# A change to a kernel

A Trainium2 kernel in Tile for eight cores. Each change is traced through the code before it is run; then its result is given, and at the end why.

## The inputs

From the reference program:

~~~python
kernel_name = 'mk_vit_tower_d1_tok_img512_r4_0a3ec5'
~~~

The reference program's inputs, by name, type and shape, before any split over the cores:

~~~text
x: bfloat16 [64, 3, 224, 224]
L0_tok_w: bfloat16 [128, 768]
L0_tok_b: bfloat16 [128]
L0_attn_Wq: bfloat16 [512, 128]
L0_attn_Wkv: bfloat16 [1024, 128]
L0_attn_Wo: bfloat16 [128, 512]
L0_ffn_router_w: bfloat16 [11, 128]
L0_ffn_W1: bfloat16 [6, 128, 341]
L0_ffn_b1: bfloat16 [6, 341]
L0_ffn_W2: bfloat16 [6, 341, 128]
L0_ffn_b2: bfloat16 [6, 128]
~~~

## The kernel

This version passes the check below.

~~~python
from contextlib import ExitStack
import concourse.bass as bass
import concourse.tile as tile
from concourse import mybir
BF = mybir.dt.bfloat16
F32 = mybir.dt.float32
I32 = mybir.dt.int32
ET = mybir.EngineType
U32 = mybir.dt.uint32
AF = mybir.ActivationFunctionType
OP = mybir.AluOpType
AX = mybir.AxisListType
PARTS = [(6,), (5, 1), (4, 2), (4, 1, 1), (3, 3), (3, 2, 1), (3, 1, 1, 1), (2, 2, 2),
         (2, 2, 1, 1), (2, 1, 1, 1, 1), (1, 1, 1, 1, 1, 1)]
ORDER = [0, 1, 2, 3, 4, 5, 7, 8, 6, 9, 10, 11, 12]
PIECES = {
    0: [(0, 0, 4, lambda h: 4 * h, lambda h: 0), (1, 0, 4, lambda h: 4 * h + 2, lambda h: 0)],
    1: [(0, 4, 2, lambda h: 4 * h, lambda h: 4), (1, 4, 2, lambda h: 4 * h + 2, lambda h: 4),
        (0, 6, 2, lambda h: 4 * h + 1, lambda h: 0), (1, 6, 1, lambda h: 3, lambda h: 3),
        (1, 7, 1, lambda h: 3, lambda h: 4 * h)],
    2: [(0, 8, 1, lambda h: 4 * h, lambda h: 6), (1, 8, 1, lambda h: 4 * h + 2, lambda h: 6),
        (0, 9, 4, lambda h: 4 * h + 1, lambda h: 2), (1, 11, 1, lambda h: 4 * h + 1, lambda h: 6),
        (1, 9, 2, lambda h: 3, lambda h: 4 * h + 1)],
    3: [],
}
GROUP = [list(range(8))]
def input_shard_spec():
    return {"x": (None, None, "core_a", "core_b")}
def kernel(tc, ins, outs):
    nc = tc.nc
    ins = {k: v[:] for k, v in ins.items()}
    x = ins["x"]
    out = outs[0][:]
    es = ExitStack()
    def bc(ap, dim, n):
        shp = list(ap.shape)
        shp[dim] = n
        return ap.broadcast_to(shp)
    def after(inst, gate):
        tc.add_manual_dep(inst.ins, gate.ins.name,
                          mybir.DependencyInfo(mybir.DependencyClass.NoSync, mybir.DependencyReason.DATA),
                          reason="one table load")
    with es:
        con = es.enter_context(tc.sbuf_pool(name="con", bufs=1))
        wk = es.enter_context(tc.sbuf_pool(name="wk", bufs=2))
        big = es.enter_context(tc.psum_pool(name="big", bufs=3))
        sm = es.enter_context(tc.psum_pool(name="sm", bufs=2))
        pid = nc.sync.partition_id()
        hb = pid % 2
        xs = con.tile([128, 2, 64, 112], BF, name="xs")
        nc.scalar.preload_act_table_set("natural_log_exp_and_others")
        wt = con.tile([128, 1024], BF, name="wt")
        nc.scalar.dma_start(out=wt[:, 0:768], in_=ins["L0_tok_w"])
        def load_row(c, hf, s, r):
            p0 = hf * 64 + c * 16
            nc.sync.dma_start(out=xs[p0:p0 + 16, s],
                              in_=x[:, c, bass.ds(hb * 64 + r * 16, 16), :].rearrange("b h w -> h b w"))
        for c in range(3):
            load_row(c, 0, 0, 0)
            load_row(c, 0, 1, 2)
        bt = con.tile([128, 128], BF, name="bt")
        nc.scalar.dma_start(out=bt[:], in_=bc(ins["L0_tok_b"].unsqueeze(0), 0, 128))
        wq = con.tile([128, 4, 128], BF, name="wq")
        nc.sync.dma_start(out=wq[:], in_=ins["L0_attn_Wq"].rearrange("(c p) d -> p c d", p=128))
        wkv = con.tile([128, 8, 128], BF, name="wkv")
        nc.sync.dma_start(out=wkv[:], in_=ins["L0_attn_Wkv"].rearrange("(c p) d -> p c d", p=128))
        for c in range(3):
            load_row(c, 1, 0, 1)
        for c in range(3):
            p0 = 64 + c * 16
            nc.sync.dma_start(out=xs[p0:p0 + 16, 1, :, 0:16],
                              in_=x[:, c, 48:64, 48:64].rearrange("b h w -> h b w"))
            nc.sync.dma_start(out=xs[p0:p0 + 16, 1, :, 16:64],
                              in_=x[:, c, 48:64, bass.ds(hb * 64, 48)].rearrange("b h w -> h b w"))
        wo = con.tile([128, 512], BF, name="wo")
        nc.sync.dma_start(out=wo[:], in_=ins["L0_attn_Wo"])
        rw = con.tile([16, 128], BF, name="rw")
        nc.sync.dma_start(out=rw[0:11], in_=ins["L0_ffn_router_w"])
        w1s, w2s, b1s = [], [], []
        SLOT = {0: [(0, 0)], 1: [(0, 1)], 2: [(0, 2), (1, 3)], 3: [(1, 4)], 4: [(1, 5)],
                5: [(1, 6), (2, 7)], 6: [(2, 8)], 7: [(2, 9)]}
        for g in range(2):
            b1r = con.tile([8, 128], BF, name=f"b1r_{g}")
            fb = ins["L0_ffn_b1"][3 * g:3 * g + 3].rearrange("e f -> (e f)")
            nc.vector.memset(b1r[:], 0.0)
            nc.sync.dma_start(out=b1r[0:7], in_=fb[0:896].rearrange("(t p) -> t p", p=128))
            nc.sync.dma_start(out=b1r[7:8, 0:127], in_=fb[896:1023].unsqueeze(0))
            b1s.append(b1r)
        b2b = con.tile([128, 6, 128], BF, name="b2b")
        for g in range(2):
            w1 = con.tile([128, 1024], BF, name=f"w1_{g}")
            nc.vector.memset(w1[:, 1023:1024], 0.0)
            nc.sync.dma_start(out=w1[:, 0:1023].rearrange("p (e f) -> p e f", e=3),
                              in_=ins["L0_ffn_W1"][3 * g:3 * g + 3].rearrange("e d f -> d e f"))
            w2 = con.tile([128, 10, 128], BF, name=f"w2_{g}")
            nc.vector.memset(w2[:, 2:4], 0.0)
            nc.vector.memset(w2[:, 6:8], 0.0)
            nc.vector.memset(w2[:, 9], 0.0)
            f2 = ins["L0_ffn_W2"][3 * g:3 * g + 3].rearrange("e f d -> (e f) d")
            nc.sync.dma_start(out=w2[:, 0:2], in_=f2[0:256].rearrange("(t p) d -> p t d", p=128))
            nc.sync.dma_start(out=w2[0:85, 2], in_=f2[256:341])
            nc.sync.dma_start(out=w2[85:128, 3], in_=f2[341:384])
            nc.sync.dma_start(out=w2[:, 4:6], in_=f2[384:640].rearrange("(t p) d -> p t d", p=128))
            nc.sync.dma_start(out=w2[0:42, 6], in_=f2[640:682])
            nc.sync.dma_start(out=w2[42:128, 7], in_=f2[682:768])
            nc.sync.dma_start(out=w2[:, 8], in_=f2[768:896])
            nc.sync.dma_start(out=w2[0:127, 9], in_=f2[896:1023])
            if g == 0:
                nc.sync.dma_start(out=b2b[:], in_=bc(ins["L0_ffn_b2"].unsqueeze(0), 0, 128))
            w1s.append(w1)
            w2s.append(w2)
        ident = con.tile([128, 128], BF, name="ident")
        nc.gpsimd.memset(ident[:], 0.0)
        nc.gpsimd.affine_select(out=ident[:], in_=ident[:], pattern=[[-1, 128]], compare_op=OP.not_equal,
                                fill=1.0, base=0, channel_multiplier=1)
        nc.vector.memset(wt[:, 768:1024], 0.0)
        mask = con.tile([128, 2, 64], BF, name="mask")
        nc.gpsimd.memset(mask[:], 0.0)
        for tr in range(2):
            sg = 1 if tr else -1
            for X in range(2):
                v = mask[X * 64:X * 64 + 64, tr]
                nc.gpsimd.affine_select(out=v, in_=v, pattern=[[sg, 64]], compare_op=OP.is_ge,
                                        fill=-8.0e6, base=0, channel_multiplier=-sg)
        sel = con.tile([128, 8, 64], BF, name="sel")
        for X in range(2):
            nc.vector.tensor_copy(
                out=sel[X * 64:X * 64 + 64],
                in_=bc(ident[X * 64:X * 64 + 64, X * 64:X * 64 + 8].unsqueeze(2), 2, 64))
        pw = con.tile([128, 11, 6], F32, name="pw")
        nc.vector.memset(pw[:], 0.0)
        for i, p in enumerate(PARTS):
            j = 0
            while j < len(p):
                k = j
                while k < len(p) and p[k] == p[j]:
                    k += 1
                nc.vector.memset(pw[:, i, j:k], p[j] / 6.0)
                j = k
        iota = con.tile([128, 11], F32, name="iota")
        nc.gpsimd.iota(iota[:], pattern=[[1, 11]], base=0, channel_multiplier=0,
                       allow_small_or_imprecise_dtypes=True)
        onesb = con.tile([128, 1], BF, name="onesb")
        nc.vector.memset(onesb[:], 1.0)
        epsb = con.tile([128, 1], F32, name="epsb")
        nc.vector.memset(epsb[:], 1e-5)
        mpads = []
        for i in range(2):
            mp = con.tile([128, 128], BF, name=f"mpad{i}")
            nc.vector.memset(mp[:], 0.0)
            mpads.append(mp)
        vs = con.tile([128, 13, 8, 65], BF, name="vs")
        nc.vector.memset(vs[:, :, :, 64:65], 1.0)
        wtT = con.tile([128, 16, 128], BF, name="wtT")
        pt = big.tile([128, 2048], BF, name="pt", tag="big")
        for pwi in range(16):
            ap = wt[:].rearrange("p (c h w) -> p (c h) w", c=4, h=16)[:, :, pwi]
            for hf in range(2):
                nc.tensor.transpose(pt[hf * 64:hf * 64 + 64, pwi * 128:(pwi + 1) * 128], ap, ident[:])
        wtTf = wtT[:].rearrange("p a b -> p (a b)")
        nc.vector.tensor_copy(out=wtTf[:, 0:1024], in_=pt[:, 0:1024])
        nc.scalar.copy(out=wtTf[:, 1024:2048], in_=pt[:, 1024:2048])
        qkvT = con.tile([128, 12, 128], BF, name="qkvT")
        pt2 = big.tile([128, 2048], BF, name="pt2", tag="big")
        for c in range(12):
            s_ = wq[:, c] if c < 4 else wkv[:, c - 4]
            nc.tensor.transpose(pt2[:, c * 128:(c + 1) * 128], s_, ident[:])
        nc.vector.tensor_copy(out=qkvT[:].rearrange("p a b -> p (a b)"), in_=pt2[:, 0:1536])
        woT = con.tile([128, 4, 128], BF, name="woT")
        rwT = con.tile([128, 2, 16], BF, name="rwT")
        b1T = con.tile([128, 2, 8], F32, name="b1T")
        pt3 = big.tile([128, 2048], BF, name="pt3", tag="big")
        for c in range(4):
            nc.tensor.transpose(pt3[:, c * 128:(c + 1) * 128], wo[:, c * 128:(c + 1) * 128], ident[:])
        nc.tensor.transpose(pt3[:, 512:523], rw[0:11, :], ident[0:11, 0:11])
        for g in range(2):
            nc.tensor.transpose(pt3[:, 528 + 8 * g:536 + 8 * g], b1s[g][:], ident[0:8, 0:8])
        nc.vector.tensor_copy(out=woT[:].rearrange("p a b -> p (a b)"), in_=pt3[:, 0:512])
        nc.vector.tensor_copy(out=rwT[:, 0, 0:11], in_=pt3[:, 512:523])
        nc.vector.tensor_scalar(out=rwT[:, 1, 0:11], in0=pt3[:, 512:523], scalar1=0.5, scalar2=None, op0=OP.mult)
        nc.vector.tensor_copy(out=b1T[:].rearrange("p a b -> p (a b)"), in_=pt3[:, 528:544])
        hs = con.tile([128, 13, 128], F32, name="hs")
        yT = con.tile([128, 1664], BF, name="yT")
        qT = con.tile([128, 4, 1600], BF, name="qT")
        kT = con.tile([128, 4, 1600], BF, name="kT")
        h2 = con.tile([128, 13, 128], F32, name="h2")
        y2T = con.tile([128, 1664], BF, name="y2T")
        chunks = [(0, 4), (4, 8), (8, 12), (12, 13)]
        def npart(pos):
            return 64 if pos == 12 else 128
        gates = []
        def layernorm_T(src, dstT, p0, p1, nm):
            n = p1 - p0
            P = npart(p0)
            st = wk.tile([128, 4, 6], F32, name="st" + nm)
            mv = wk.tile([128, 4, 2], F32, name="mv" + nm)
            for i in range(n):
                nc.vector.bn_stats(out=st[0:P, i], in_=src[0:P, p0 + i])
                nc.vector.bn_aggr(out=mv[0:P, i], in_=st[0:P, i])
            rs = wk.tile([128, 4], F32, name="rs" + nm)
            nc.scalar.activation(rs[0:P, 0:n], mv[0:P, 0:n, 1], AF.Ln, bias=epsb[0:P])
            gates.append(nc.scalar.activation(rs[0:P, 0:n], rs[0:P, 0:n], AF.Exp, scale=-0.5))
            ps = sm.tile([128, 512], BF, name="lnps", tag="sm")
            for i in range(n):
                yb = wk.tile([128, 128], BF, name="yb" + nm, bufs=4)
                nc.gpsimd.tensor_scalar(out=yb[0:P], in0=src[0:P, p0 + i], scalar1=mv[0:P, i, 0:1],
                                        scalar2=rs[0:P, i:i + 1], op0=OP.subtract, op1=OP.mult)
                nc.tensor.transpose(ps[:, i * 128:i * 128 + P], yb[0:P], ident[0:P, 0:P])
            w = n * 128 if P == 128 else 64
            nc.scalar.copy(out=dstT[:, p0 * 128:p0 * 128 + w], in_=ps[:, 0:w])
        def tok_lhs(t, pwi):
            hf = 0 if t < 7 else 64
            xv = xs[hf:hf + 48]
            xm = xv.rearrange("p s b w -> p (s b) w")
            if t <= 10:
                return [(0, 128, xm[:, :, (t % 7) * 16 + pwi])]
            if t == 11:
                return [(0, 64, xm[:, 0:64, 64 + pwi]), (64, 64, xm[:, 0:64, 96 + pwi])]
            return [(0, 64, xm[:, 0:64, 80 + pwi])]
        def embed(p0, p1):
            AB = big.tile([128, 2, 4, 128], F32, name="emb", tag="big")
            place = {}
            cnt = [0, 0]
            for pos in range(p0, p1):
                hfi = 0 if ORDER[pos] < 7 else 1
                place[pos] = (hfi, cnt[hfi])
                cnt[hfi] += 1
            for j in range(4):
                todo = [pos for pos in range(p0, p1) if place[pos][1] == j]
                for pwi in range(16):
                    for pos in todo:
                        t = ORDER[pos]
                        hfi, k = place[pos]
                        for o0, m, lh in tok_lhs(t, pwi):
                            nc.tensor.matmul(AB[o0:o0 + m, hfi, k], lhsT=lh,
                                             rhs=wtT[hfi * 64:hfi * 64 + 48, pwi], start=(pwi == 0), stop=(pwi == 15))
            P = npart(p0)
            q0 = p0
            for hfi in range(2):
                n = cnt[hfi]
                if n:
                    nc.vector.tensor_tensor(out=hs[0:P, q0:q0 + n], in0=AB[0:P, hfi, 0:n],
                                            in1=bc(bt[0:P].unsqueeze(1), 1, n), op=OP.add)
                q0 += n
        def qkv(ci):
            p0, p1 = chunks[ci]
            c0 = p0 * 128
            w = 64 if p0 == 12 else (p1 - p0) * 128
            for i, (dst, b0) in enumerate(((qT, 0), (kT, 4))):
                for cc in range(2):
                    ps = big.tile([128, 2, 512], F32, name="qkps", tag="big")
                    for j in range(2):
                        nc.tensor.matmul(ps[:, j, 0:w], lhsT=qkvT[:, b0 + cc * 2 + j], rhs=yT[:, c0:c0 + w],
                                         start=True, stop=True)
                    nc.scalar.copy(out=dst[:, cc * 2:cc * 2 + 2, c0:c0 + w], in_=ps[:, :, 0:w])
            for pos in range(p0, p1):
                P = npart(pos)
                ps = sm.tile([128, 512], F32, name="vps", tag="sm")
                nc.tensor.matmul(ps[0:P], lhsT=yT[:, pos * 128:pos * 128 + P],
                                 rhs=qkvT[:, 8:12].rearrange("p a b -> p (a b)"), start=True, stop=True)
                eng = nc.vector.tensor_copy if pos % 2 == 0 else nc.scalar.copy
                eng(out=vs[0:P, pos, :, 0:64], in_=ps[0:P].rearrange("p (h d) -> p h d", h=8))
        def attention(gi):
            poss = [2 * gi, 2 * gi + 1] if gi < 6 else [12]
            nt = len(poss)
            Xs = [0, 1] if gi < 6 else [0]
            P = 64 * len(Xs)
            def masks(dst, tr):
                for pi in range(2):
                    for X in Xs:
                        nc.tensor.matmul(dst[X * 64:X * 64 + 64, pi, 0:nt].rearrange("p a b c -> p (a b) c"),
                                         lhsT=ident[pi * 64:pi * 64 + 64, pi * 64:pi * 64 + 64],
                                         rhs=bc(mask[pi * 64:pi * 64 + 64, tr].unsqueeze(1), 1, nt * 4),
                                         start=True, stop=False)
            def prod(dst, a, b, fin):
                for ti, pos in enumerate(poss):
                    for c in range(4):
                        for X in Xs:
                            for pi in range(2):
                                cols = slice(pos * 128 + X * 64, pos * 128 + X * 64 + 64)
                                nc.tensor.matmul(dst[X * 64:X * 64 + 64, pi, ti, c],
                                                 lhsT=a[pi * 64:pi * 64 + 64, c, cols],
                                                 rhs=b[pi * 64:pi * 64 + 64, c, cols], start=False,
                                                 stop=(fin and ti == nt - 1 and c == 3))
            S = big.tile([128, 2, 2, 4, 64], F32, name="S", tag="big")
            masks(S, 0)
            prod(S, qT, kT, True)
            mp = mpads[gi % 2]
            nc.vector.tensor_reduce(out=mp[0:P].rearrange("p (a b) -> p a b", a=2)[:, :, 0:nt * 4],
                                    in_=S[0:P, :, 0:nt].rearrange("p a b c d -> p a (b c) d"),
                                    axis=AX.X, op=OP.max, negate=True)
            ST = big.tile([128, 2, 2, 4, 64], F32, name="ST", tag="big")
            masks(ST, 1)
            prod(ST, kT, qT, False)
            mps = sm.tile([128, 128], BF, name="mps", tag="sm")
            nc.tensor.transpose(mps[:, 0:P], mp[0:P], ident[0:P, 0:P])
            mT = wk.tile([128, 128], BF, name="mT")
            nc.vector.tensor_copy(out=mT[:, 0:P], in_=mps[:, 0:P])
            for ti, pos in enumerate(poss):
                for c in range(4):
                    for X in Xs:
                        for pi in range(2):
                            nc.tensor.matmul(ST[X * 64:X * 64 + 64, pi, ti, c],
                                             lhsT=sel[pi * 64:pi * 64 + 64, ti * 4 + c],
                                             rhs=mT[pi * 64:pi * 64 + 64, X * 64:X * 64 + 64],
                                             start=False, stop=(ti == nt - 1 and c == 3))
            PT = wk.tile([128, 2, 2, 4, 64], BF, name="PT")
            gates.append(nc.scalar.activation(PT[0:P, :, 0:nt].rearrange("p a b c d -> p a (b c) d"),
                                              ST[0:P, :, 0:nt].rearrange("p a b c d -> p a (b c) d"),
                                              AF.Exp, scale=0.125))
            for ti, pos in enumerate(poss):
                O = big.tile([128, 2, 512], F32, name="O", tag="big")
                def pv(X, pi):
                    for c in range(4):
                        yield (O[X * 64:X * 64 + 64, pi, c * 65:c * 65 + 65], PT[X * 64:X * 64 + 64, pi, ti, c],
                               vs[X * 64:X * 64 + 64, pos, 2 * c + pi])
                seq = []
                if len(Xs) == 2:
                    for a, b in zip(pv(0, 0), pv(1, 1)):
                        seq += [a, b]
                    for a, b in zip(pv(1, 0), pv(0, 1)):
                        seq += [a, b]
                else:
                    seq = list(pv(0, 0)) + list(pv(0, 1))
                for o_, l_, r_ in seq:
                    nc.tensor.matmul(o_, lhsT=l_, rhs=r_, start=True, stop=True)
                Ov = O[0:P, :, 0:260].rearrange("p a (c e) -> p a c e", e=65)
                rz = wk.tile([128, 2, 4], F32, name="rz")
                nc.vector.reciprocal(out=rz[0:P], in_=Ov[:, :, :, 64])
                on = wk.tile([128, 4, 2, 64], BF, name="on")
                nc.vector.tensor_tensor(out=on[0:P].rearrange("p c a d -> p a c d"), in0=Ov[:, :, :, 0:64],
                                        in1=bc(rz[0:P].unsqueeze(3), 3, 64), op=OP.mult)
                ops = sm.tile([128, 512], BF, name="ops", tag="sm")
                for c in range(4):
                    nc.tensor.transpose(ops[:, c * 128:c * 128 + P], on[0:P, c].rearrange("p a d -> p (a d)"),
                                        ident[0:P, 0:P])
                oT = wk.tile([128, 4, 128], BF, name="oT")
                nc.scalar.copy(out=oT[:, :, 0:P], in_=ops[:].rearrange("p (c t) -> p c t", c=4)[:, :, 0:P])
                at = sm.tile([128, 128], F32, name="at", tag="sm")
                for c in range(4):
                    nc.tensor.matmul(at[0:P], lhsT=oT[:, c, 0:P], rhs=woT[:, c], start=(c == 0), stop=(c == 3))
                nc.vector.tensor_tensor(out=h2[0:P, pos], in0=at[0:P], in1=hs[0:P, pos], op=OP.add)
        lg4 = con.tile([128, 4, 16], F32, name="lg4")
        nc.vector.memset(lg4[:], 0.0)
        def logits(ci):
            p0, p1 = chunks[ci]
            lgp = sm.tile([128, 16], F32, name="lgp", tag="sm")
            items = [(pos, X) for pos in range(p0, p1) for X in range(npart(pos) // 64)]
            for n, (pos, X) in enumerate(items):
                shared = ORDER[pos] == 7 and X == 1
                c0 = pos * 128 + X * 64
                for dup in range(2):
                    nc.tensor.matmul(lgp[dup * 64:dup * 64 + 64, 0:11], lhsT=y2T[:, c0:c0 + 64],
                                     rhs=rwT[:, 1 if shared else 0, 0:11], start=(n == 0), stop=(n == len(items) - 1))
            nc.vector.tensor_copy(out=lg4[:, ci, 0:11], in_=lgp[:, 0:11])
        def E(ci):
            embed(*chunks[ci])
            layernorm_T(hs, yT, *chunks[ci], "a")
        def A(*gs):
            for g in gs:
                attention(g)
        def L(ci):
            layernorm_T(h2, y2T, *chunks[ci], "b")
            logits(ci)
        E(0)
        qkv(0)
        A(0)
        E(1)
        A(1)
        L(0)
        qkv(1)
        A(2)
        E(3)
        E(2)
        A(3)
        L(1)
        qkv(3)
        qkv(2)
        A(6, 4, 5)
        L(3)
        L(2)
        lg = con.tile([128, 16], F32, name="lg")
        nc.vector.tensor_reduce(out=lg[:], in_=lg4[:].rearrange("p c f -> p f c"), axis=AX.X, op=OP.add)
        lga = con.tile([128, 8, 16], F32, name="lga")
        with tc.collective(replica_groups=GROUP, shared_outs=[lga[:]], sems=1) as cc:
            (recv,) = cc.sems
            inc = cc.remote_dma_broadcast_einops(lga[:], lg[:], remote_sem=recv, repeat="R p f -> S p R f")
            cc.wait_inc(recv, inc, acquire=[lga[:]])
        ls = con.tile([128, 16], F32, name="ls")
        nc.vector.tensor_reduce(out=ls[:], in_=lga[:].rearrange("p r f -> p f r"), axis=AX.X, op=OP.add)
        nc.vector.tensor_scalar(out=ls[:], in0=ls[:], scalar1=1.0 / 196.0, scalar2=None, op0=OP.mult)
        m8 = con.tile([128, 8], F32, name="m8")
        i8 = con.tile([128, 8], U32, name="i8")
        nc.vector.max(out=m8[:], in_=ls[:, 0:11])
        nc.vector.max_index(out=i8[:], in_max=m8[:], in_values=ls[:, 0:11])
        i8f = con.tile([128, 8], F32, name="i8f")
        nc.vector.tensor_copy(out=i8f[:], in_=i8[:])
        dl = con.tile([128, 1], F32, name="dl")
        nc.vector.tensor_tensor(out=dl[:], in0=m8[:, 0:1], in1=m8[:, 1:2], op=OP.subtract)
        th = con.tile([128, 1], F32, name="th")
        gelu_gate = [nc.scalar.activation(th[:], dl[:], AF.Tanh, scale=0.5)]
        w12 = con.tile([128, 2], F32, name="w12")
        nc.vector.tensor_scalar(out=w12[:, 0:1], in0=th[:], scalar1=0.5, scalar2=0.5, op0=OP.mult, op1=OP.add)
        nc.vector.tensor_scalar(out=w12[:, 1:2], in0=th[:], scalar1=-0.5, scalar2=0.5, op0=OP.mult, op1=OP.add)
        oh = con.tile([128, 2, 11], F32, name="oh")
        for k in range(2):
            nc.vector.tensor_scalar(out=oh[:, k], in0=iota[:], scalar1=i8f[:, k:k + 1], scalar2=w12[:, k:k + 1],
                                    op0=OP.is_equal, op1=OP.mult)
        sw = con.tile([128, 11], F32, name="sw")
        nc.vector.tensor_tensor(out=sw[:], in0=oh[:, 0], in1=oh[:, 1], op=OP.add)
        we6 = con.tile([128, 6, 11], F32, name="we6")
        nc.vector.tensor_tensor(out=we6[:], in0=pw[:].rearrange("p a e -> p e a"),
                                in1=bc(sw[:].unsqueeze(1), 1, 6), op=OP.mult)
        we = con.tile([128, 6], F32, name="we")
        nc.vector.tensor_reduce(out=we[:], in_=we6[:], axis=AX.X, op=OP.add)
        nc.vector.scalar_tensor_tensor(out=we[:], in0=we[:], scalar=1e-6, in1=we[:], op0=OP.is_gt, op1=OP.mult)
        any_ = con.tile([128, 1], BF, name="any_")
        nc.vector.tensor_reduce(out=any_[:], in_=we[:, 3:6], axis=AX.X, op=OP.max)
        nps = sm.tile([128, 16], F32, name="nps", tag="sm")
        nc.tensor.matmul(nps[0:1, 0:1], lhsT=any_[:], rhs=onesb[:], start=True, stop=True)
        need_i = con.tile([1, 1], I32, name="need_i")
        nc.vector.tensor_scalar(out=need_i[:], in0=nps[0:1, 0:1], scalar1=0.0, scalar2=None, op0=OP.is_gt)
        wb = con.tile([128, 128], F32, name="wb")
        nc.vector.tensor_scalar(out=wb[:], in0=b2b[:, 0], scalar1=we[:, 0:1], scalar2=None, op0=OP.mult)
        for e in range(1, 6):
            nc.vector.scalar_tensor_tensor(out=wb[:], in0=b2b[:, e], scalar=we[:, e:e + 1], in1=wb[:],
                                           op0=OP.mult, op1=OP.add)
        for p0, p1 in chunks:
            P = npart(p0)
            nc.gpsimd.tensor_tensor(out=h2[0:P, p0:p1], in0=h2[0:P, p0:p1],
                                    in1=bc(wb[0:P].unsqueeze(1), 1, p1 - p0), op=OP.add)
        ob = con.tile([128, 13, 128], BF, name="ob")
        FORDER = [0, 1, 3, 2]
        for inst in gelu_gate:
            for gt_ in gates:
                after(inst, gt_)
        def ffn1(g, ci, gt):
            p0, p1 = chunks[ci]
            c0 = p0 * 128
            w = 64 if p0 == 12 else (p1 - p0) * 128
            for f2_ in range(4):
                ps = big.tile([128, 2, 512], F32, name="f1ps", tag="big")
                for j in range(2):
                    f = f2_ * 2 + j
                    nc.tensor.matmul(ps[:, j, 0:w], lhsT=w1s[g][:, f * 128:(f + 1) * 128], rhs=y2T[:, c0:c0 + w],
                                     start=True, stop=True)
                    a = nc.scalar.activation(gt[:, f, c0:c0 + w], ps[:, j, 0:w], AF.Gelu, bias=b1T[:, g, f:f + 1])
                    if g == 0:
                        for gt_ in gates[-4:]:
                            after(a, gt_)
        def ffn2(g, ci, gt, fin):
            p0, p1 = chunks[ci]
            P = npart(p0)
            nt = p1 - p0
            for e in range(3):
                ps = sm.tile([128, 4, 128], F32, name="f2ps", tag="sm")
                ks = [(f, s) for f in range(8) for (ee, s) in SLOT[f] if ee == e]
                for i in range(nt):
                    for n_, (f, s) in enumerate(ks):
                        nc.tensor.matmul(ps[0:P, i], lhsT=gt[:, f, (p0 + i) * 128:(p0 + i) * 128 + P],
                                         rhs=w2s[g][:, s], start=(n_ == 0), stop=(n_ == len(ks) - 1))
                nc.vector.scalar_tensor_tensor(
                    out=(ob if fin and e == 2 else h2)[0:P, p0:p1], in0=ps[0:P, 0:nt],
                    scalar=we[0:P, 3 * g + e:3 * g + e + 1], in1=h2[0:P, p0:p1], op0=OP.mult, op1=OP.add)
        gt0 = con.tile([128, 8, 1600], BF, name="gt0")
        for ci in FORDER:
            ffn1(0, ci, gt0)
        need = nc.values_load(need_i[0:1, 0:1], engines=(ET.PE, ET.Activation, ET.DVE), min_val=0, max_val=1)
        with tc.If(need != 0, preferred_fallthrough_block=False):
            gt1 = con.tile([128, 8, 1600], BF, name="gt1")
            for ci in FORDER:
                ffn1(1, ci, gt1)
            for ci in FORDER:
                ffn2(1, ci, gt1, False)
        oall = con.tile([128, 8, 13, 128], BF, name="oall")
        nc.vector.memset(ob[64:128, 12], 0.0)
        ov = out.rearrange("b (h w) d -> b h w d", h=14)
        engs = [nc.sync, nc.scalar]
        k = 0
        def store(ranks, X, pos, n, row, col):
            nonlocal k
            b, l, d = 64, len(ranks), 128
            src = oall[X * 64:X * 64 + 64, ranks[0]:ranks[-1] + 1:max(1, ranks[-1] - ranks[0]) if l == 2 else 1,
                       pos:pos + n]
            r0 = ranks[0]
            a, bq, hbm = r0 // 4, (r0 // 2) % 2, r0 % 2
            dr = ov[:, a * 7 + row(hbm), bq * 7 + col(hbm):bq * 7 + col(hbm) + n]
            engs[k % 2].dma_start(out=dr, in_=src[:, 0])
            k += 1
        def stores(ci):
            for a in range(2):
                for bq in range(2):
                    for hbm in range(2):
                        R = [a * 4 + bq * 2 + hbm]
                        for X, pos, n, row, col in PIECES[ci]:
                            if (X, pos) == (1, 6) and hbm == 1:
                                continue
                            store(R, X, pos, n, row, col)
        with tc.collective(replica_groups=GROUP, shared_outs=[oall[:]], sems=3) as cc:
            for si, cis in enumerate(([0], [1], [3, 2])):
                for ci in cis:
                    ffn2(0, ci, gt0, True)
                p0 = chunks[cis[-1]][0]
                p1 = chunks[cis[0]][1]
                inc = cc.remote_dma_broadcast_einops(
                    oall[:, :, p0:p1].rearrange("p r t d -> p r (t d)"),
                    ob[:, p0:p1].rearrange("p t d -> p (t d)"), remote_sem=cc.sems[si], repeat="R p f -> S p R f")
                cc.wait_inc(cc.sems[si], inc, acquire=[oall[:, :, p0:p1]])
                for ci in cis:
                    stores(ci)
~~~

## The check

Each version is built for the chip and then run in the instruction-level simulator with its race detector on. The run must end, and the outputs must be finite and agree with the reference within bounds. A version can fail by a data race, a semaphore race, a deadlock, NaN or inf, wrong values, a read of memory that it has not written, or a refusal by the build. The simulator fills memory that was never written with NaN and refuses most reads of bytes that still belong to an earlier tile. Tile gives a tile its slot at its first write; tiles of one tag take their slots in the order in which the code first writes them, while other ready work may be reordered; a deadlock over slots is found when the kernel is built.

## Change 1, to the kernel above

~~~diff
--- before.py
+++ after.py
@@ -64,6 +64,8 @@
         nc.sync.dma_start(out=wq[:], in_=ins["L0_attn_Wq"].rearrange("(c p) d -> p c d", p=128))
         wkv = con.tile([128, 8, 128], BF, name="wkv")
         nc.sync.dma_start(out=wkv[:], in_=ins["L0_attn_Wkv"].rearrange("(c p) d -> p c d", p=128))
+        wo = con.tile([128, 512], BF, name="wo")
+        nc.sync.dma_start(out=wo[:], in_=ins["L0_attn_Wo"])
         for c in range(3):
             load_row(c, 1, 0, 1)
         for c in range(3):
@@ -72,8 +74,6 @@
                               in_=x[:, c, 48:64, 48:64].rearrange("b h w -> h b w"))
             nc.sync.dma_start(out=xs[p0:p0 + 16, 1, :, 16:64],
                               in_=x[:, c, 48:64, bass.ds(hb * 64, 48)].rearrange("b h w -> h b w"))
-        wo = con.tile([128, 512], BF, name="wo")
-        nc.sync.dma_start(out=wo[:], in_=ins["L0_attn_Wo"])
         rw = con.tile([16, 128], BF, name="rw")
         nc.sync.dma_start(out=rw[0:11], in_=ins["L0_ffn_router_w"])
         w1s, w2s, b1s = [], [], []
@@ -161,24 +161,30 @@
         nc.vector.tensor_copy(out=wtTf[:, 0:1024], in_=pt[:, 0:1024])
         nc.scalar.copy(out=wtTf[:, 1024:2048], in_=pt[:, 1024:2048])
         qkvT = con.tile([128, 12, 128], BF, name="qkvT")
-        pt2 = big.tile([128, 2048], BF, name="pt2", tag="big")
-        for c in range(12):
-            s_ = wq[:, c] if c < 4 else wkv[:, c - 4]
-            nc.tensor.transpose(pt2[:, c * 128:(c + 1) * 128], s_, ident[:])
-        nc.vector.tensor_copy(out=qkvT[:].rearrange("p a b -> p (a b)"), in_=pt2[:, 0:1536])
         woT = con.tile([128, 4, 128], BF, name="woT")
         rwT = con.tile([128, 2, 16], BF, name="rwT")
         b1T = con.tile([128, 2, 8], F32, name="b1T")
-        pt3 = big.tile([128, 2048], BF, name="pt3", tag="big")
-        for c in range(4):
-            nc.tensor.transpose(pt3[:, c * 128:(c + 1) * 128], wo[:, c * 128:(c + 1) * 128], ident[:])
-        nc.tensor.transpose(pt3[:, 512:523], rw[0:11, :], ident[0:11, 0:11])
-        for g in range(2):
-            nc.tensor.transpose(pt3[:, 528 + 8 * g:536 + 8 * g], b1s[g][:], ident[0:8, 0:8])
-        nc.vector.tensor_copy(out=woT[:].rearrange("p a b -> p (a b)"), in_=pt3[:, 0:512])
-        nc.vector.tensor_copy(out=rwT[:, 0, 0:11], in_=pt3[:, 512:523])
-        nc.vector.tensor_scalar(out=rwT[:, 1, 0:11], in0=pt3[:, 512:523], scalar1=0.5, scalar2=None, op0=OP.mult)
-        nc.vector.tensor_copy(out=b1T[:].rearrange("p a b -> p (a b)"), in_=pt3[:, 528:544])
+        def prep_qkv():
+            pt2 = big.tile([128, 2048], BF, name="pt2", tag="big")
+            for c in range(12):
+                s_ = wq[:, c] if c < 4 else wkv[:, c - 4]
+                nc.tensor.transpose(pt2[:, c * 128:(c + 1) * 128], s_, ident[:])
+            q2 = qkvT[:].rearrange("p a b -> p (a b)")
+            nc.vector.tensor_copy(out=q2[:, 0:768], in_=pt2[:, 0:768])
+            nc.scalar.copy(out=q2[:, 768:1536], in_=pt2[:, 768:1536])
+        def prep_wo():
+            pt3 = sm.tile([128, 1024], BF, name="pt3", tag="sm")
+            for c in range(4):
+                nc.tensor.transpose(pt3[:, c * 128:(c + 1) * 128], wo[:, c * 128:(c + 1) * 128], ident[:])
+            nc.vector.tensor_copy(out=woT[:].rearrange("p a b -> p (a b)"), in_=pt3[:, 0:512])
+        def prep_small():
+            pt4 = sm.tile([128, 1024], BF, name="pt4", tag="sm")
+            nc.tensor.transpose(pt4[:, 0:11], rw[0:11, :], ident[0:11, 0:11])
+            for g in range(2):
+                nc.tensor.transpose(pt4[:, 16 + 8 * g:24 + 8 * g], b1s[g][:], ident[0:8, 0:8])
+            nc.vector.tensor_copy(out=rwT[:, 0, 0:11], in_=pt4[:, 0:11])
+            nc.vector.tensor_scalar(out=rwT[:, 1, 0:11], in0=pt4[:, 0:11], scalar1=0.5, scalar2=None, op0=OP.mult)
+            nc.vector.tensor_copy(out=b1T[:].rearrange("p a b -> p (a b)"), in_=pt4[:, 16:32])
         hs = con.tile([128, 13, 128], F32, name="hs")
         yT = con.tile([128, 1664], BF, name="yT")
         qT = con.tile([128, 4, 1600], BF, name="qT")
@@ -200,11 +206,18 @@
             rs = wk.tile([128, 4], F32, name="rs" + nm)
             nc.scalar.activation(rs[0:P, 0:n], mv[0:P, 0:n, 1], AF.Ln, bias=epsb[0:P])
             gates.append(nc.scalar.activation(rs[0:P, 0:n], rs[0:P, 0:n], AF.Exp, scale=-0.5))
+            nb = wk.tile([128, 4], F32, name="nb" + nm)
+            nc.vector.scalar_tensor_tensor(out=nb[0:P, 0:n], in0=mv[0:P, 0:n, 0], scalar=-1.0, in1=rs[0:P, 0:n],
+                                           op0=OP.mult, op1=OP.mult)
             ps = sm.tile([128, 512], BF, name="lnps", tag="sm")
             for i in range(n):
                 yb = wk.tile([128, 128], BF, name="yb" + nm, bufs=4)
-                nc.gpsimd.tensor_scalar(out=yb[0:P], in0=src[0:P, p0 + i], scalar1=mv[0:P, i, 0:1],
-                                        scalar2=rs[0:P, i:i + 1], op0=OP.subtract, op1=OP.mult)
+                if i % 2 == 0:
+                    nc.vector.tensor_scalar(out=yb[0:P], in0=src[0:P, p0 + i], scalar1=mv[0:P, i, 0:1],
+                                            scalar2=rs[0:P, i:i + 1], op0=OP.subtract, op1=OP.mult)
+                else:
+                    nc.scalar.activation(yb[0:P], src[0:P, p0 + i], AF.Identity, scale=rs[0:P, i:i + 1],
+                                         bias=nb[0:P, i:i + 1])
                 nc.tensor.transpose(ps[:, i * 128:i * 128 + P], yb[0:P], ident[0:P, 0:P])
             w = n * 128 if P == 128 else 64
             nc.scalar.copy(out=dstT[:, p0 * 128:p0 * 128 + w], in_=ps[:, 0:w])
@@ -265,13 +278,15 @@
             nt = len(poss)
             Xs = [0, 1] if gi < 6 else [0]
             P = 64 * len(Xs)
-            def masks(dst, tr):
+            def masks(dst, tr, gate=None):
                 for pi in range(2):
                     for X in Xs:
-                        nc.tensor.matmul(dst[X * 64:X * 64 + 64, pi, 0:nt].rearrange("p a b c -> p (a b) c"),
-                                         lhsT=ident[pi * 64:pi * 64 + 64, pi * 64:pi * 64 + 64],
-                                         rhs=bc(mask[pi * 64:pi * 64 + 64, tr].unsqueeze(1), 1, nt * 4),
-                                         start=True, stop=False)
+                        mm = nc.tensor.matmul(dst[X * 64:X * 64 + 64, pi, 0:nt].rearrange("p a b c -> p (a b) c"),
+                                              lhsT=ident[pi * 64:pi * 64 + 64, pi * 64:pi * 64 + 64],
+                                              rhs=bc(mask[pi * 64:pi * 64 + 64, tr].unsqueeze(1), 1, nt * 4),
+                                              start=True, stop=False)
+                        if gate is not None:
+                            after(mm, gate)
             def prod(dst, a, b, fin):
                 for ti, pos in enumerate(poss):
                     for c in range(4):
@@ -289,13 +304,13 @@
             nc.vector.tensor_reduce(out=mp[0:P].rearrange("p (a b) -> p a b", a=2)[:, :, 0:nt * 4],
                                     in_=S[0:P, :, 0:nt].rearrange("p a b c d -> p a (b c) d"),
                                     axis=AX.X, op=OP.max, negate=True)
-            ST = big.tile([128, 2, 2, 4, 64], F32, name="ST", tag="big")
-            masks(ST, 1)
-            prod(ST, kT, qT, False)
             mps = sm.tile([128, 128], BF, name="mps", tag="sm")
             nc.tensor.transpose(mps[:, 0:P], mp[0:P], ident[0:P, 0:P])
             mT = wk.tile([128, 128], BF, name="mT")
-            nc.vector.tensor_copy(out=mT[:, 0:P], in_=mps[:, 0:P])
+            cp = nc.vector.tensor_copy(out=mT[:, 0:P], in_=mps[:, 0:P])
+            ST = big.tile([128, 2, 2, 4, 64], F32, name="ST", tag="big")
+            masks(ST, 1, cp)
+            prod(ST, kT, qT, False)
             for ti, pos in enumerate(poss):
                 for c in range(4):
                     for X in Xs:
@@ -363,20 +378,23 @@
             layernorm_T(h2, y2T, *chunks[ci], "b")
             logits(ci)
         E(0)
+        prep_qkv()
         qkv(0)
+        prep_wo()
         A(0)
         E(1)
         A(1)
-        L(0)
         qkv(1)
         A(2)
         E(3)
         E(2)
         A(3)
-        L(1)
         qkv(3)
         qkv(2)
         A(6, 4, 5)
+        prep_small()
+        L(0)
+        L(1)
         L(3)
         L(2)
         lg = con.tile([128, 16], F32, name="lg")
~~~

### Trace

1. Hunks in order.
 - `wo` load moves ahead of the later `xs` loads on the sync queue.
 - The `pt2`/`pt3` blocks become `prep_qkv`, `prep_wo` and `prep_small`. `pt2` keeps tag "big"; `pt3` and the new `pt4` take tag "sm". The `qkvT` copy splits at column 768.
 - `layernorm_T` gains `nb` (tags "nba", "nbb"). `yb` is written by Vector for even i and by Scalar for odd i, no longer by GpSimd.
 - `masks` gets a `gate`. `ST` moves after the `mT` copy and is gated on it.
 - Call order: prep calls inserted; L(0) and L(1) move after A(6, 4, 5).

2. `wo`. Its only reader is `prep_wo`, traced after the load. The destination is its own `con` tile, so only queue position changes, and data dependencies come from tile accesses. Closed.

3. Who writes the prepared tiles before their readers? `qkvT` is read first in `qkv(0)`, and the calls run E(0), prep_qkv(), qkv(0). `woT` is read first in the `at` matmuls of A(0); prep_wo() precedes A(0). `rwT` is read in `logits`, whose first call is now L(0), after prep_small(). `b1T` is read in `ffn1`, later still. E(0) needs only `wtT`, `xs`, `bt` and `ident`, none of them moved. Every column read is written: `qkvT` as 0:768 plus 768:1536, `woT` as 512 columns, `rwT` as 0:11 in both halves, `b1T` as 16 columns.

4. PSUM shapes. "big" holds 3 slots of 4096 B, which is 6 banks; "sm" holds 2 slots of 2048 B, which is 2 banks; 8 in all. `pt3` and `pt4` are [128, 1024] BF, 2048 B, one bank each, the same as `vps`. No growth.

5. `qkvT` split. Vector reads bytes 0..1535 of `pt2`, bank 0. Scalar reads bytes 1536..3071, which touches bank 0 up to 2047 and then bank 1. Can the two reads meet in bank 0? The Trainium skill's PSUM page says that two engines on one bank and quadrant collide, reads with reads included. The older split of `pt` at 1024 avoids that; this one does not. However, both are accesses of one Tile tile, and the framework serializes any same-bank pair from two engines within a tensor. So Scalar waits for Vector or the reverse: time lost, no collision.

6. `pt4` transposes. `pt4[:, 0:11]` has an odd count of 2-byte elements. By the PSUM page the last slot is paired with zero, so column 11 becomes 0. Columns 16:24 and 24:32 take the two `b1s` transposes, on even starts. Copies read 0:11 and 16:32, so column 11 is never used and 12..15 are never read. Reads of bf16 PSUM by Vector into SBUF are legal.

7. Normalisation values. `nb = (mv[..,0] * -1.0) * rs`, shape [P, n] for all three operands. For i = 1 Scalar computes `rs*x + nb = (x - mean)*rs`, up to rounding, then bf16. For i = 0 Vector subtracts and multiplies as GpSimd did. n = 4 gives Vector, Scalar, Vector, Scalar; for chunk (12, 13), n = 1 and P = 64, so only Vector runs, with `nb[0:64, 0:1]` written and unused. `rs` is complete before `nb` because `nb` follows the Exp in the trace. Scale and bias as [P, 1] pointers are allowed by the ScalarE page, and all inputs start at partition 0, so no quadrant mismatch arises.

8. Activation table. Could `Identity` force a wrong table? The Trainium skill's ScalarE page says that cheap functions, copy and identity included, sit in every set, and that a load is placed before any activation that needs one. Safe on values.

9. `gates[-4:]` in `ffn1`. Formerly the last four were A(4), A(5), L(3), L(2); now they are the Exps of L(0), L(1), L(3), L(2). Does a softmax Exp escape? L(0) reads `h2` 0..3 from A(0) and A(1); L(1) 4..7 from A(2) and A(3); L(3) position 12 from A(6); L(2) 8..11 from A(4) and A(5). So these four Exps are downstream of every attention Exp, and of the embedding norms. The tanh still takes the whole list. No backward edge appears.

10. `ST` reorder. New order per attention: `S`, reduce into `mp`, `mps` transpose, `cp`, then `masks(ST, 1, cp)`, `prod`, the `sel` matmuls. Does `cp` depend on `ST`? It reads `mps`, which comes from `mp`, which comes from `S`. None touches `ST`, so the edge cp → mask matmul runs forward. It is NoSync between DVE and PE, so it only orders the schedule; no correctness rests on it, because the `sel` matmuls read `mT` through an ordinary tracked dependency. Mask start=True still precedes `prod` and `sel` on the same regions, so accumulation is unchanged. The call `masks(S, 0)` leaves gate None.

11. Slots. "big" order begins pt, emb(0), pt2, qkps×4, S, ST, O, O. The fourth tile, the first qkps, takes the slot of `pt`, whose copies come earlier. S takes a slot from a finished qkps; ST likewise; O for ti = 0 reuses a qkps slot, O for ti = 1 reuses that of S, read by the reduce before. "sm" order: lnps, vps×4, pt3, mps, ops, at, ops, at. With two slots, each tile waits for a slot freed by an earlier tile whose last reader is earlier in the trace: likely mps on vps, ops on pt3 (copied to `woT`), at on mps (copied by `cp`). At the end: at, pt4, lnps, lgp, repeated. `lnps` likely waits on an `at` read by the h2 add; `lgp` likely waits on `pt4`, read by three copies. All point backward, so no cycle forms. `yb` has 4 slots for at most 4 tiles per call.

12. Moved L(0). `h2` gains `wb` on GpSimd only after the logits exchange, so the norms still read pre-bias `h2`; `wb`'s add is a tracked write after those reads. `lg4` columns 0..3 by ci are all written before the `lg` reduce.

13. SBUF sum, padded to 32 B. `con` through `y2T` is 116480; router tiles and `wb` take it to 118624; `ob` 121952; `gt0` and `gt1` 173152; `oall` 199776. `wk` before: 384 + 128 + 128 + 2048 + 512 + 4096 + 64 + 2048 + 2048 = 11456, total 211232. `nb` adds 2 tags × 2 × 32 = 128, total 211360. Against about 208 KiB, about 1,500 B remain.

14. Weighing. No fault was met. The riskiest new access is the Scalar read `pt2[:, 768:1536]` sharing bank 0 with Vector; it is closed by both copies being accesses of one tile, `pt2`, which the framework orders by bank. A lesser doubt is whether the builder takes a NoSync edge between PE and DVE, whose handling the printed lines do not show. The forecast is that the version should pass.

Verdict before the run: it passes the check (chance of passing: 88 in 100).

### Result

The version passed the check.

## Why change 1 passed

A near version read memory that it had not written, or went out of bounds:

~~~text
concourse.bass_interp.WorkerFailure: Worker process crashed during simulation: 1 (exit code 1), 2 (exit code 1), 3 (exit code 1), 4 (exit code 1), 5 (exit code 1), 6 (exit code 1), 7 (exit code 1), 8 (exit code 1)
Worker 1 raised RuntimeError: Attempt to read data for sbuf tensor woT_270 (id: 32) accessed memory that's uninitialized
(The other workers' errors are in this exception's `raised`, and on stderr.)
~~~

From that version to this one:

~~~diff
--- before.py
+++ after.py
@@ -65,4 +65,6 @@
         wkv = con.tile([128, 8, 128], BF, name="wkv")
         nc.sync.dma_start(out=wkv[:], in_=ins["L0_attn_Wkv"].rearrange("(c p) d -> p c d", p=128))
+        wo = con.tile([128, 512], BF, name="wo")
+        nc.sync.dma_start(out=wo[:], in_=ins["L0_attn_Wo"])
         for c in range(3):
             load_row(c, 1, 0, 1)
@@ -73,6 +75,4 @@
             nc.sync.dma_start(out=xs[p0:p0 + 16, 1, :, 16:64],
                               in_=x[:, c, 48:64, bass.ds(hb * 64, 48)].rearrange("b h w -> h b w"))
-        wo = con.tile([128, 512], BF, name="wo")
-        nc.sync.dma_start(out=wo[:], in_=ins["L0_attn_Wo"])
         rw = con.tile([16, 128], BF, name="rw")
         nc.sync.dma_start(out=rw[0:11], in_=ins["L0_ffn_router_w"])
@@ -381,6 +381,6 @@
         prep_qkv()
         qkv(0)
+        prep_wo()
         A(0)
-        prep_wo()
         E(1)
         A(1)
~~~

The change turns straight-line preparation into functions called later, so each call must be traced before the first reader of what it writes. The deciding case is `woT`. Its only writer is the `tensor_copy` at the end of `prep_wo`, and its first reader is `rhs=woT[:, c]` in the `at` matmuls of A(0). In the passing version `prep_wo()` stands directly before `A(0)`.

In the near version it stood after `A(0)`. The diff also moves the load of `wo`, but that load is issued before `prep_wo()` in both versions. The message names `woT_270` as uninitialized, and A(0) is the only call there that reads `woT` before the writer. Tile tracks a read after a write in the order the code issues them. With the reader issued first, the later copy is ordered behind the read, and nothing fills the tile in time. That order comes from the code; the refusal comes from the message.

The other prepared tiles keep the same order: `prep_qkv()` before `qkv(0)`, and `prep_small()` before L(0), the first user of `rwT`, and before `ffn1`, the user of `b1T`.

The `pt2` copies, which Vector and Scalar both read from one bank, are accesses of one tile, and Tile serializes such a pair.

The trace in hindsight. The forecast was right. Step 3 decided it: it set `woT`'s first read in the `at` matmuls of A(0) and closed it with `prep_wo()` ahead of that call, the very order the near version lacked. Step 14 ranked the shared bank of `pt2` as riskiest, while the near version shows the call order was the fragile point. Recounted: 8 PSUM banks, the slot order in "big" and "sm", 211360 B of SBUF with about 1,500 B left, and the four gates of step 9 all hold.

Step 3's list of what E(0) needs leaves out `epsb`, which is set earlier and not moved.

The result settles step 14's open doubt: the builder accepts the NoSync edge from `cp` to the mask matmuls. For the chip, the `pt2` bank pair is not run.

To carry over. When inline preparation is moved into functions called later, list for each tile they write the first call that reads it, and check that the writer is called earlier in the code; Tile orders accesses as issued and will not move a late writer ahead of its reader.
